# A change to a kernel

A Trainium2 kernel in raw Bass. Each change is traced through the code before it is run; then its result is given, and at the end why.

## The inputs

From the reference program:

~~~python
kernel_name = 'mk_conv_preact_d2_conv_nchw768_r2_e7c208'
~~~

The reference program's inputs, by name, type and shape:

~~~text
x: float32 [16, 384, 32, 32]
L0_conv_offset: float32 [48, 2]
~~~

## The kernel

This version passes the check below.

~~~python
import numpy as np
import concourse.bass as bass
from concourse import mybir
from contextlib import ExitStack
FP32 = mybir.dt.float32
FP16 = mybir.dt.float16
INT32 = mybir.dt.int32
ALU = mybir.AluOpType
ACT = mybir.ActivationFunctionType
AX = mybir.AxisListType
BATCH, CHANNELS, HEIGHT, WIDTH = 16, 384, 32, 32
PIXELS = HEIGHT * WIDTH
OFFSETS = 48
BIND = CHANNELS // OFFSETS
PX_SCALE = 64.0
CT = CHANNELS // 128
GROUP = CHANNELS // 32
EPS = 1e-5
TARGET = 512
ROUND = 12582912.0
FAR = 31.5
HALF_SCALE = 256.0
RING = 12
EXTRA = BATCH - RING
DEEP = 3
EARLY = 2
FAST = 9
TAPS_X, TAPS_Y = WIDTH, 6
MORE_LINKS = 33
CHUNKS = 8
LATE_PATCH = {4: (0, 1), 5: (2,), 6: (3,), 7: (4, 5)}
SUM_PAIRS = [(a, b) for a in range(CT) for b in range(CT) if abs(a - b) <= 1]
CLUSTER = 8
CLUSTERS = OFFSETS // CLUSTER
SP_CLUSTERS, ACT_CLUSTERS = (0, 5, 2), (4, 1, 3)
BY_TILE = (0, BATCH - 2, BATCH - 1)
G_IOTA, G_DX, G_DY, G_NEAR = 0, 48, 83, 92
G_ROW = G_NEAR + 44
G_COL = G_ROW + CHUNKS
G_SPAN = G_COL + 1
G_INSIDE = G_SPAN + WIDTH + 2
G_EYE = G_INSIDE + WIDTH + 2
G_SUM = G_EYE + 128
G_HAD = G_SUM + 128 * len(SUM_PAIRS)
G_END = G_HAD + 128
SPLIT = (1, 2)
HELD = {1: 4, 2: 3}
PLUS, MINUS, PLUS_TWO, MINUS_TWO = range(4)
def geometry_constants():
    g = np.zeros((128, G_END), np.float32)
    p = np.arange(128)
    yi, xi = p // WIDTH, p % WIDTH
    g[:, G_IOTA:G_IOTA + OFFSETS] = np.arange(OFFSETS)
    g[:, G_DX:G_DX + 32] = xi[:, None] - np.arange(32)[None]
    g[:, G_DX + 32:G_DX + 35] = [-1, 0, 1]
    g[:, G_DY:G_DY + 6] = yi[:, None] - np.arange(6)[None] + 1
    g[:, G_DY + 6:G_DY + 9] = [-1, 0, 1]
    g[:, G_NEAR:G_NEAR + 44] = np.abs(g[:, G_DX:G_DX + 44]) <= 1
    g[:, G_ROW:G_ROW + CHUNKS] = 4 * np.arange(CHUNKS)[None] + yi[:, None]
    g[:, G_COL] = xi
    g[:, G_SPAN:G_INSIDE] = np.arange(-1, WIDTH + 1)
    g[:, G_INSIDE + 1:G_INSIDE + 1 + WIDTH] = 1
    g[:, G_EYE:G_EYE + 128] = np.eye(128)
    for n, (a, b) in enumerate(SUM_PAIRS):
        g[:, G_SUM + 128 * n:G_SUM + 128 * (n + 1)] = (128 * b + p[:, None]) // GROUP == (128 * a + p[None]) // GROUP
    g[:, G_HAD:G_HAD + 128] = hadamard()
    return g
def hadamard():
    h = np.array([[1.0]], np.float32)
    while h.shape[0] < 128:
        h = np.block([[h, h], [h, -h]])
    return h
def hadamard_constants():
    h = hadamard() / HALF_SCALE
    return np.concatenate([h, -h, 2 * h, -2 * h], axis=1).astype(np.float16)
def place_of(i):
    return (i - EXTRA) % RING
def blocks_in(u):
    return (FAST - u + DEEP - 1) // DEEP
def build(nc, x_pad, offset, geo, had, out):
    ds = bass.ds
    x1_rows = nc.dram_tensor("x1_rows", [CHANNELS, BATCH * PIXELS], FP32).ap()
    stat_rows = nc.dram_tensor("stat_rows", [CHANNELS, BATCH * 2], FP32).ap()
    gn_rows = nc.dram_tensor("gn_rows", [CHANNELS, BATCH * 2], FP32).ap()
    x_bcp = x_pad[:, PIXELS:PIXELS + CHANNELS * PIXELS].rearrange("b (t c n) -> b c t n", t=CT, c=128)
    out_v = out.rearrange("b (t c) h w -> b c t (h w)", t=CT)
    ctx = ExitStack()
    with ctx:
        def sb(name, shape, dt=FP32):
            return ctx.enter_context(nc.sbuf_tensor(name, shape, dt))
        def sem(name):
            return ctx.enter_context(nc.semaphore(name))
        ring = sb("ring", [128, CT, RING, PIXELS])
        blk = sb("blk", [128, 2 * DEEP, PIXELS])
        other_a = sb("other_a", [128, PIXELS])
        parts = sb("parts", [128, 6, 2, PIXELS], FP16)
        geo_sb = sb("geo_sb", [128, G_END])
        had_sb = sb("had_sb", [128, 4, 128], FP16)
        first_w = sb("first_w", [128, 2, 128])
        beta = sb("beta", [128, BATCH])
        off_sb = sb("off_sb", [128, 2 * OFFSETS])
        rank = sb("rank", [128, OFFSETS])
        scrap = sb("scrap", [128, 4])
        count_f = sb("count_f", [128, 1])
        count_i = sb("count_i", [128, 1], INT32)
        sel = sb("sel", [128, FAST, 5])
        norm = sb("norm", [128, FAST, 2])
        view = sb("view", [128, FAST, CHUNKS + 1])
        place = sb("place", [128, FAST, 3], INT32)
        rows = sb("rows", [128, OFFSETS + CLUSTERS], INT32)
        halfstat = sb("halfstat", [128, 4, CT - 1, 2, 6])
        pivot = sb("pivot", [128, BATCH])
        sums = sb("sums", [128, 2, BATCH])
        stat = sb("stat", [128, CT, BATCH, 2])
        gn = sb("gn", [128, CT, BATCH, 2])
        tmp = sb("tmp", [128, 3, CT, BATCH])
        moment = sb("moment", [128, CT, 2, BATCH])
        blk_gn = sb("blk_gn", [128, FAST, 2])
        blk_half = sb("blk_half", [128, DEEP, 2, 6])
        blk_stat = sb("blk_stat", [128, DEEP, 2])
        early = parts[:, :, :, :].rearrange("p a b c -> p (a b c)").bitcast(FP32)
        wide = early[:, 0:OFFSETS * OFFSETS]
        flip = early[:, 0:2 * PIXELS].rearrange("p (u j c) -> p u j c", u=2, c=128)
        conv_w = early[:, OFFSETS * OFFSETS:OFFSETS * OFFSETS + FAST * TAPS_Y * TAPS_X]\
            .rearrange("p (k y x) -> p k y x", k=FAST, y=TAPS_Y)
        spare = OFFSETS * OFFSETS + FAST * TAPS_Y * TAPS_X
        px = early[:, spare:spare + 5 * OFFSETS].rearrange("p (v f) -> p v f", v=5)
        spare += 5 * OFFSETS
        wk = early[:, spare:spare + 6 * OFFSETS].rearrange("p (v f) -> p v f", v=6)
        spare += 6 * OFFSETS
        taps = early[:, spare:spare + FAST * 44].rearrange("p (k d) -> p k d", k=FAST)
        spare += FAST * 44
        place_f = early[:, spare:spare + FAST * 3].rearrange("p (k d) -> p k d", k=FAST)
        axes = EARLY * 2
        in_view = wk.rearrange("p v f -> p (v f)")[:, 0:axes * (WIDTH + 2)].rearrange("p (k a c) -> p k a c", k=EARLY, a=2)
        product = wk.rearrange("p v f -> p (v f)")[:, axes * (WIDTH + 2):axes * (2 * WIDTH + 2)]\
            .rearrange("p (k a c) -> p k a c", k=EARLY, a=2)
        tap3 = wk.rearrange("p v f -> p (v f)")[:, axes * (2 * WIDTH + 2):axes * (2 * WIDTH + 5)]\
            .rearrange("p (k a c) -> p k a c", k=EARLY, a=2)
        share = early[:, 2 * PIXELS:2 * PIXELS + axes * WIDTH].rearrange("p (k a c) -> p k a c", k=EARLY, a=2)
        aside = [other_a[:, :], early[:, 5 * PIXELS:6 * PIXELS]]
        ps = [ctx.enter_context(nc.psum_tensor(f"ps{n}", [128, 2, 512], FP32)) for n in range(4)]
        load_done = [sem(f"load_done{n}") for n in range(4)]
        const_in = sem("const_in")
        dve_link = sem("dve_link")
        stat_done = sem("stat_done")
        sum_stat_done = sem("sum_stat_done")
        rank_done = sem("rank_done")
        place_done = sem("place_done")
        exp_in = sem("exp_in")
        exp_done = sem("exp_done")
        conv_w_done = sem("conv_w_done")
        sum_in = sem("sum_in")
        sum_done = sem("sum_done")
        std_in = sem("std_in")
        std_done = sem("std_done")
        gn_done = sem("gn_done")
        x_in = [sem(f"x_in{u}") for u in range(DEEP)]
        shift_in = [sem(f"shift_in{u}") for u in range(DEEP)]
        gn_in = [sem(f"gn_in{k}") for k in range(FAST)]
        centred = sem("centred")
        slope_ready = sem("slope_ready")
        mean_share = sem("mean_share")
        partial_done = sem("partial_done")
        flipped = sem("flipped")
        flip_masked = sem("flip_masked")
        convolved = sem("convolved")
        x1_done = sem("x1_done")
        blk_stat_done = sem("blk_stat_done")
        blk_out = [sem(f"blk_out{u}") for u in range(DEEP)]
        xn_done = [sem(f"xn_done{t}") for t in range(CT)]
        first_w_done = sem("first_w_done")
        high_done = {t: sem(f"high_done{t}") for t in SPLIT}
        low_done = {t: sem(f"low_done{t}") for t in SPLIT}
        beta_in = sem("beta_in")
        product_done = {m: sem(f"product_done{m}") for m in (2, 0, 1)}
        result_done = {m: sem(f"result_done{m}") for m in (2, 0, 1)}
        store_done = [sem(f"store_done{u}") for u in range(2)]
        reload_done = sem("reload_done")
        patch_done = sem("patch_done")
        late_patch_done = sem("late_patch_done")
        stat_patched = sem("stat_patched")
        gn_out = sem("gn_out")
        stat_out = sem("stat_out")
        more_link = sem("more_link")
        more_placed = sem("more_placed")
        more_exp_in = sem("more_exp_in")
        more_exp_done = sem("more_exp_done")
        more_conv_w = sem("more_conv_w")
        more_in = sem("more_in")
        more_centred = sem("more_centred")
        more_flipped = sem("more_flipped")
        more_masked = sem("more_masked")
        more_convolved = sem("more_convolved")
        more_ready = sem("more_ready")
        more_out = sem("more_out")
        more_patched = sem("more_patched")
        block = ctx.enter_context(nc.Block())
        def bc(ap, shape):
            return ap.broadcast_to(shape)
        def scaled(n, t):
            return blk[:, 2 * (t - 1) + n % 2, :]
        spare_parts = blk[:, 4, :].bitcast(FP16).rearrange("p (a n) -> p a n", a=2)
        def part_of(n, t, part):
            if t == 1:
                return parts[:, n % HELD[1], part, :]
            if n % HELD[2] == 2:
                return spare_parts[:, part, :]
            return parts[:, HELD[1] + n % HELD[2], part, :]
        def low(eng, n, t):
            eng.wait_ge(high_done[t], n + 1)
            eng.tensor_tensor(part_of(n, t, 1), scaled(n, t), part_of(n, t, 0), ALU.subtract).then_inc(low_done[t], 1)
        def patch(eng, clusters, first, count, signal, ready=None):
            def row_of(n):
                return eng.value_load(rows[0:1, n:n + 1], min_val=0, max_val=CHANNELS - BIND)
            def fetch(f, row):
                tile, part = BIND * f // 128, BIND * f % 128
                eng.dma_start(ring[part:part + BIND, tile, 0:count, :],
                              x1_rows[ds(row, BIND), first * PIXELS:(first + count) * PIXELS]
                              .rearrange("c (b n) -> c b n", n=PIXELS)).then_inc(signal, 16)
            at = {}
            if ready is not None and first:
                at = {n: row_of(n) for cluster in clusters for n in (OFFSETS + cluster, *range(CLUSTER * cluster, CLUSTER * (cluster + 1)))}
            for cluster in clusters:
                members = range(CLUSTER * cluster, CLUSTER * (cluster + 1))
                if ready is None:
                    for f in members:
                        fetch(f, row_of(f))
                else:
                    with eng.If((at[OFFSETS + cluster] if at else row_of(OFFSETS + cluster)) < FAST * BIND):
                        rows_of = [at[f] if at else row_of(f) for f in members]
                        for f, row in zip(members, rows_of):
                            with eng.If(row < FAST * BIND):
                                ready()
                                fetch(f, row)
        def fast_blocks_out(eng):
            for u in range(DEEP):
                eng.wait_ge(blk_out[u], 32 * blocks_in(u))
        def patch_kept(eng, clusters, active):
            with eng.If(active > FAST):
                eng.wait_ge(more_out, 32 * (OFFSETS - FAST))
                fast_blocks_out(eng)
                patch(eng, clusters, EXTRA, RING, more_patched)
                eng.wait_ge(more_patched, 16 * OFFSETS)
            patch(eng, clusters, EXTRA, RING, patch_done, lambda: fast_blocks_out(eng))
        def fetch_gn(eng, k):
            at = eng.value_load(place[0:1, k, 0:1], min_val=0, max_val=CHANNELS - BIND)
            eng.dma_start(blk_gn[:, k, :], gn_rows[ds(at, BIND), :].rearrange("c (b k) -> b c k", k=2)).then_inc(gn_in[k], 16)
        @block.sync
        def _(sp):
            sp.dma_start(off_sb[:, :], bc(offset.rearrange("(a f) k -> a (f k)", a=1), [128, 2 * OFFSETS])).then_inc(const_in, 16)
            sp.dma_start(geo_sb[:, :], geo).then_inc(const_in, 16)
            sp.dma_start(had_sb[:, :, :], had.rearrange("p (s n) -> p s n", s=4)).then_inc(const_in, 16)
            def fetch_shifted(k):
                at = sp.value_load(place[0:1, k, 2:3], min_val=1, max_val=PIXELS * (CHANNELS - BIND + 2) - 1)
                if k >= DEEP:
                    sp.wait_ge(flipped, k - DEEP + 1)
                sp.dma_start(blk[:, DEEP + k % DEEP, :],
                             x_pad[:, ds(at, BIND * PIXELS)].rearrange("b (c n) -> b c n", c=BIND)).then_inc(shift_in[k % DEEP], 16)
            def fetch_plain(k):
                at = sp.value_load(place[0:1, k, 1:2], min_val=PIXELS, max_val=PIXELS * (CHANNELS - BIND + 1))
                if k >= DEEP:
                    sp.wait_ge(blk_out[k % DEEP], 32 * (k // DEEP))
                sp.dma_start(blk[:, k % DEEP, :],
                             x_pad[:, ds(at, BIND * PIXELS)].rearrange("b (c n) -> b c n", c=BIND)).then_inc(x_in[k % DEEP], 16)
            for i in range(BATCH):
                if i >= 4:
                    sp.wait_ge(load_done[i % 4], 16 * (i // 4))
                if i >= RING:
                    sp.wait_ge(stat_done, i - RING + 1)
                    sp.wait_ge(sum_stat_done, i - RING + 1)
                sp.dma_start(ring[:, :, place_of(i), :], x_bcp[i]).then_inc(load_done[i % 4], 16)
                if i == RING - 1:
                    sp.wait_ge(place_done, 1)
                    for k in range(EARLY):
                        fetch_shifted(k)
            for k in range(EARLY, DEEP + EARLY):
                fetch_shifted(k)
            for k in range(DEEP):
                fetch_plain(k)
            sp.wait_ge(gn_done, 1)
            sp.dma_start(gn_rows.rearrange("(t c) n -> c t n", t=CT), gn[:, :, :, :].rearrange("c t b k -> c t (b k)")).then_inc(gn_out, 16)
            sp.wait_ge(gn_out, 16)
            for k in range(EARLY):
                fetch_gn(sp, k)
            for k in range(DEEP + EARLY, FAST + 2):
                if k < FAST:
                    fetch_gn(sp, k)
                    fetch_shifted(k)
                fetch_plain(k - 2)
            active = sp.value_load(count_i[0:1, 0:1], min_val=0, max_val=OFFSETS)
            with sp.If(active > FAST):
                for u in range(DEEP):
                    sp.wait_ge(blk_out[u], 32 * blocks_in(u))
                with sp.Fori(FAST, OFFSETS) as k:
                    m = k - FAST
                    sp.wait_ge(more_placed, 1)
                    sp.sem_clear(more_placed)
                    c_at = sp.value_load(place[0:1, 0, 0:1], min_val=0, max_val=CHANNELS - BIND)
                    x_at = sp.value_load(place[0:1, 0, 1:2], min_val=PIXELS, max_val=PIXELS * (CHANNELS - BIND + 1))
                    s_at = sp.value_load(place[0:1, 0, 2:3], min_val=1, max_val=PIXELS * (CHANNELS - BIND + 2) - 1)
                    sp.dma_start(blk[:, 0, :], x_pad[:, ds(x_at, BIND * PIXELS)].rearrange("b (c n) -> b c n", c=BIND)).then_inc(more_in, 16)
                    sp.dma_start(blk[:, DEEP, :], x_pad[:, ds(s_at, BIND * PIXELS)].rearrange("b (c n) -> b c n", c=BIND)).then_inc(more_in, 16)
                    sp.dma_start(blk_gn[:, 0, :], gn_rows[ds(c_at, BIND), :].rearrange("c (b k) -> b c k", k=2)).then_inc(more_in, 16)
                    sp.wait_ge(more_ready, m + 1)
                    sp.dma_start(x1_rows[ds(k * BIND, BIND), :].rearrange("c (b n) -> b c n", b=BATCH), blk[:, 0, :]).then_inc(more_out, 16)
                    sp.dma_start(stat_rows[ds(c_at, BIND), :].rearrange("c (b k) -> b c k", k=2), blk_stat[:, 0, :]).then_inc(more_out, 16)
            def stored(n):
                return 16 * sum(CT if i in BY_TILE else 1 for i in range(n % 2, n + 1, 2))
            def store(n):
                i = n + EXTRA
                if n >= 2:
                    sp.wait_ge(store_done[n % 2], stored(n - 2))
                if n in BY_TILE:
                    for t in (2, 0, 1):
                        sp.wait_ge(result_done[t], n + 1)
                        sp.dma_start(out_v[i % BATCH][:, t, :], ring[:, t, place_of(i), :]).then_inc(store_done[n % 2], 16)
                else:
                    for t in (2, 0, 1):
                        sp.wait_ge(result_done[t], n + 1)
                    sp.dma_start(out_v[i % BATCH], ring[:, :, place_of(i), :]).then_inc(store_done[n % 2], 16)
            def reload(j):
                sp.wait_ge(store_done[j % 2], stored(j))
                sp.dma_start(ring[:, :, j, :], x_bcp[j]).then_inc(reload_done, 16)
            patch_kept(sp, SP_CLUSTERS, active)
            for n in range(BATCH):
                if n in (1, EXTRA):
                    reload(n - 1)
                store(n)
                if 1 < n < EXTRA:
                    reload(n - 1)
                if n in LATE_PATCH:
                    if n == min(LATE_PATCH):
                        with sp.If(active > FAST):
                            sp.wait_ge(reload_done, 16 * EXTRA)
                            patch(sp, range(CLUSTERS), 0, EXTRA, more_patched)
                            sp.wait_ge(more_patched, 16 * 2 * OFFSETS)
                    patch(sp, LATE_PATCH[n], 0, EXTRA, late_patch_done, lambda: sp.wait_ge(reload_done, 16 * EXTRA))
            for n in range(BATCH - 2, BATCH):
                sp.wait_ge(store_done[n % 2], stored(n))
        @block.gpsimd
        def _(pool):
            def leave(k, u):
                c_at = pool.value_load(place[0:1, k, 0:1], min_val=0, max_val=CHANNELS - BIND)
                pool.wait_ge(x1_done, k + 1)
                pool.dma_start(x1_rows[BIND * k:BIND * (k + 1), :].rearrange("c (b n) -> b c n", b=BATCH), blk[:, u, :]).then_inc(blk_out[u], 16)
                pool.wait_ge(blk_stat_done, k + 1)
                pool.dma_start(stat_rows[ds(c_at, BIND), :].rearrange("c (b k) -> b c k", k=2), blk_stat[:, u, :]).then_inc(blk_out[u], 16)
            image = [128, HEIGHT, WIDTH]
            for k in range(EARLY):
                pool.wait_ge(slope_ready, k + 1)
                pool.tensor_tensor(aside[k].rearrange("p (y x) -> p y x", y=HEIGHT),
                                   bc(share[:, k, 1, :].rearrange("p (y o) -> p y o", o=1), image),
                                   bc(share[:, k, 0, :].rearrange("p (o x) -> p o x", o=1), image), ALU.mult).then_inc(mean_share, 1)
            pool.wait_ge(rank_done, 1)
            pool.wait_ge(place_done, 1)
            pool.wait_ge(stat_out, 16)
            for k in range(FAST):
                leave(k, k % DEEP)
            active = pool.value_load(count_i[0:1, 0:1], min_val=0, max_val=OFFSETS)
            fast_blocks_out(pool)
            with pool.If(active > FAST):
                pool.wait_ge(more_out, 32 * (OFFSETS - FAST))
            pool.dma_start(stat[:, :, :, :].rearrange("p t b k -> p t (b k)"),
                          stat_rows.rearrange("(t c) n -> c t n", t=CT)).then_inc(stat_patched, 16)
        @block.scalar
        def _(act):
            act.wait_ge(exp_in, 1)
            act.activation(taps[:, :, :], taps[:, :, :], ACT.Exp, scale=-2.0).then_inc(exp_done, 1)
            for i in range(BATCH):
                act.wait_ge(load_done[i % 4], 16 * (i // 4 + 1))
                image = ring[:, CT - 1, place_of(i), :]
                if i >= 1:
                    act.wait_ge(sum_stat_done, i)
                act.activation(pivot[:, i:i + 1], image[:, 0:1], ACT.Copy)
                act.activation(aside[0], image, ACT.Identity,
                               bias=image[:, 0:1], scale=-1.0, accum_out=sums[:, 0, i:i + 1])
                act.activation(aside[1], image, ACT.Square,
                               bias=image[:, 0:1], scale=-1.0, accum_out=sums[:, 1, i:i + 1]).then_inc(sum_stat_done, 1)
                k = i - RING
                if 0 <= k < EARLY:
                    act.wait_ge(conv_w_done, 1)
                    act.wait_ge(flipped, k + 1)
                    for j in range(CHUNKS):
                        last = act.activation(flip[:, k, j, :], ps[k][:, j // 4, 128 * (j % 4):128 * (j % 4 + 1)],
                                              ACT.Copy, scale=view[:, k, j:j + 1])
                    last.then_inc(flip_masked, 1)
            act.wait_ge(std_in, 1)
            act.activation(tmp[:, 1, :, :], tmp[:, 1, :, :], ACT.Sqrt).then_inc(std_done, 1)
            def centre(k, u):
                act.wait_ge(shift_in[u], 16 * (k // DEEP + 1))
                act.wait_ge(gn_in[k], 16)
                act.activation(blk[:, DEEP + u, :], blk[:, DEEP + u, :], ACT.Identity,
                               bias=blk_gn[:, k, 0:1], scale=1.0).then_inc(centred, 1)
            act.wait_ge(gn_done, 1)
            act.dma_start(stat_rows.rearrange("(t c) n -> c t n", t=CT), stat[:, :, :, :].rearrange("c t b k -> c t (b k)")).then_inc(stat_out, 16)
            act.wait_ge(gn_out, 16)
            for k in range(EARLY, DEEP + EARLY):
                fetch_gn(act, k)
            for k in range(EARLY, FAST):
                centre(k, k % DEEP)
            active = act.value_load(count_i[0:1, 0:1], min_val=0, max_val=OFFSETS)
            with act.If(active > FAST):
                with act.Fori(FAST, OFFSETS) as k:
                    m = k - FAST
                    act.wait_ge(more_exp_in, m + 1)
                    act.activation(taps[:, 0:1, :], taps[:, 0:1, :], ACT.Exp, scale=-2.0).then_inc(more_exp_done, 1)
                    act.wait_ge(more_in, 48 * m + 48)
                    act.activation(blk[:, DEEP, :], blk[:, DEEP, :], ACT.Identity,
                                   bias=blk_gn[:, 0, 0:1], scale=1.0).then_inc(more_centred, 1)
            patch_kept(act, ACT_CLUSTERS, active)
            act.wait_ge(std_in, 2)
            act.activation(tmp[:, 1, :, :], tmp[:, 1, :, :], ACT.Sqrt).then_inc(std_done, 1)
            act.wait_ge(gn_done, 2)
            def weigh_first(n):
                if n >= 2:
                    act.wait_ge(product_done[2], n - 1)
                act.activation(first_w[:, n % 2, :], geo_sb[:, G_HAD:G_HAD + 128], ACT.Copy,
                               scale=gn[:, 0, (n + EXTRA) % BATCH, 0:1]).then_inc(first_w_done, 1)
            def normalise(n, t):
                i = n + EXTRA
                if n >= 2:
                    act.wait_ge(low_done[t], n - 1)
                act.activation(scaled(n, t), ring[:, t, place_of(i), :], ACT.Identity,
                               bias=gn[:, t, i % BATCH, 1:2], scale=gn[:, t, i % BATCH, 0:1]).then_inc(xn_done[t], 1)
            def high(n, t):
                if n >= HELD[t]:
                    act.wait_ge(product_done[1 if t == 1 else 0], n - HELD[t] + 1)
                act.wait_ge(xn_done[t], n + 1)
                act.activation(part_of(n, t, 0), scaled(n, t), ACT.Copy).then_inc(high_done[t], 1)
            act.wait_ge(patch_done, 16 * FAST)
            for n in range(BATCH):
                if n == RING:
                    act.wait_ge(late_patch_done, 16 * FAST)
                weigh_first(n)
                for t in SPLIT:
                    normalise(n, t)
                for t in SPLIT:
                    high(n, t)
        @block.tensor
        def _(pe):
            pe.wait_ge(const_in, 48)
            def group_sums(count, bank, values):
                pe.wait_ge(sum_in, count)
                for n, (a, b) in enumerate(SUM_PAIRS):
                    rhs = values(b)
                    width = rhs.shape[-1]
                    last = pe.matmul(ps[0][:, bank, width * a:width * (a + 1)],
                                     geo_sb[:, G_SUM + 128 * n:G_SUM + 128 * (n + 1)], rhs,
                                     start=(n == 0), stop=(n == len(SUM_PAIRS) - 1))
                last.then_inc(sum_done, 1)
            eye = geo_sb[:, G_EYE:G_EYE + 128]
            def transpose_block(pixels, shifted):
                for j in range(CHUNKS):
                    last = pe.transpose(pixels[:, j // 4, 128 * (j % 4):128 * (j % 4 + 1)],
                                        shifted[:, 128 * j:128 * (j + 1)], eye)
                return last
            def convolve_block(sums, pixels, weights):
                for bank in range(2):
                    seen = 16 * bank
                    for j in range(3 * bank, 3 * bank + 5):
                        lo = max(4 * j - 1, 16 * bank)
                        hi = min(4 * j + 5, 16 * bank + 16)
                        for a, b in ((lo, seen), (seen, hi)):
                            if a < b:
                                last = pe.matmul(sums[:, bank, 32 * (a - 16 * bank):32 * (b - 16 * bank)],
                                                 pixels[:, j, :], weights[:, a - (4 * j - 1):b - (4 * j - 1), :],
                                                 start=(j == 3 * bank), stop=(j == 3 * bank + 4 and b == hi))
                        seen = hi
                return last
            def transposes(k):
                if k < EARLY:
                    pe.wait_ge(shift_in[k], 16)
                else:
                    pe.wait_ge(centred, k - EARLY + 1)
                if k >= 2:
                    pe.wait_ge(flip_masked, k - 1)
                transpose_block(ps[k % 2], blk[:, DEEP + k % DEEP, :]).then_inc(flipped, 1)
            def convolve(k):
                pe.wait_ge(flip_masked, k + 1)
                if 2 <= k < 2 + EARLY:
                    pe.wait_ge(partial_done, k - 1)
                elif k >= 2:
                    pe.wait_ge(x1_done, k - 1)
                convolve_block(ps[2 + k % 2], flip[:, k % 2], conv_w[:, k]).then_inc(convolved, 1)
            pe.wait_ge(conv_w_done, 1)
            for k in range(EARLY):
                transposes(k)
            for k in range(EARLY):
                convolve(k)
            group_sums(1, 0, lambda b: stat[:, b, :, 0])
            group_sums(2, 1, lambda b: moment[:, b, 1, :])
            pe.wait_ge(gn_done, 1)
            transposes(EARLY)
            for k in range(EARLY, FAST):
                if k + 1 < FAST:
                    transposes(k + 1)
                convolve(k)
            pe.wait_ge(rank_done, 1)
            active = pe.value_load(count_i[0:1, 0:1], min_val=0, max_val=OFFSETS)
            with pe.If(active > FAST):
                pe.wait_ge(x1_done, FAST)
                with pe.Fori(FAST, OFFSETS) as k:
                    m = k - FAST
                    pe.wait_ge(more_centred, m + 1)
                    transpose_block(ps[0], blk[:, DEEP, :]).then_inc(more_flipped, 1)
                    pe.wait_ge(more_masked, m + 1)
                    pe.wait_ge(more_conv_w, m + 1)
                    convolve_block(ps[2], flip[:, 1], conv_w[:, 0]).then_inc(more_convolved, 1)
            group_sums(3, 0, lambda b: moment[:, b, :, :].rearrange("p k b -> p (k b)"))
            pe.wait_ge(gn_done, 2)
            pe.matmul(ps[3][:, 1, 0:BATCH], geo_sb[:, G_HAD:G_HAD + 128], gn[:, 0, :, 1],
                      start=True, stop=True).then_inc(beta_in, 1)
            def split_product(n, t, sign, ends):
                for part in range(2):
                    for h in range(2):
                        last = pe.matmul(ps[n % 4][:, h, :], had_sb[:, sign, :], part_of(n, t, part)[:, 512 * h:512 * (h + 1)],
                                         start=False, stop=ends and part == 1, skip_group_check=True)
                return last
            def all_three(n):
                pe.wait_ge(first_w_done, n + 1)
                if n >= 4:
                    pe.wait_ge(result_done[1], n - 3)
                for h in range(2):
                    pe.matmul(ps[n % 4][:, h, :], first_w[:, n % 2, :], ring[:, 0, place_of(n + EXTRA), 512 * h:512 * (h + 1)],
                              start=True, stop=False, skip_group_check=True)
                pe.wait_ge(low_done[1], n + 1)
                split_product(n, 1, PLUS, False)
                pe.wait_ge(low_done[2], n + 1)
                split_product(n, 2, MINUS, True).then_inc(product_done[2], 1)
            def last_again(n):
                pe.wait_ge(result_done[2], n + 1)
                split_product(n, 2, PLUS_TWO, True).then_inc(product_done[0], 1)
            def middle_again(n):
                pe.wait_ge(result_done[0], n + 1)
                split_product(n, 1, MINUS_TWO, True).then_inc(product_done[1], 1)
            for n in range(BATCH + 2):
                if n < BATCH:
                    all_three(n)
                if 1 <= n <= BATCH:
                    last_again(n - 1)
                if n >= 2:
                    middle_again(n - 2)
        @block.vector
        def _(dve):
            links = [0]
            def link(ins):
                links[0] += 1
                ins.then_inc(dve_link, 1)
                dve.wait_ge(dve_link, links[0])
            dve.wait_ge(const_in, 48)
            iota = geo_sb[:, G_IOTA:G_IOTA + OFFSETS]
            off_v = off_sb[:, :].rearrange("p (f k) -> p k f", k=2)
            o, rnd = wk[:, 0:2, :], px[:, 1:3, :]
            link(dve.tensor_scalar(o, off_v, PX_SCALE, 64.0, ALU.mult, ALU.min))
            link(dve.tensor_scalar(o, o, -64.0, None, ALU.max))
            link(dve.tensor_scalar(wk[:, 2:4, :], o, ROUND, None, ALU.add))
            link(dve.tensor_scalar(rnd, wk[:, 2:4, :], ROUND, None, ALU.subtract))
            link(dve.tensor_tensor(px[:, 3:5, :], o, rnd, ALU.subtract))
            dve.tensor_copy(px[:, 0, :], iota)
            link(dve.tensor_tensor(wk[:, 4:6, :], rnd, rnd, ALU.mult))
            link(dve.tensor_scalar(wk[:, 4:6, :], wk[:, 4:6, :], FAR * FAR, None, ALU.is_lt))
            link(dve.tensor_tensor(wk[:, 0, :], wk[:, 4, :], wk[:, 5, :], ALU.mult))
            link(dve.tensor_reduce(count_f[:, :], wk[:, 0, :], AX.X, ALU.add))
            dve.tensor_copy(count_i[:, :], count_f[:, :])
            link(dve.scalar_tensor_tensor(wk[:, 1, :], wk[:, 0, :], -float(OFFSETS), iota, ALU.mult, ALU.add))
            wide_v = wide.rearrange("p (f g) -> p f g", f=OFFSETS)
            full = [128, OFFSETS, OFFSETS]
            link(dve.tensor_tensor(wide_v, bc(wk[:, 1:2, :], full),
                                   bc(wk[:, 1, :].rearrange("p (f o) -> p f o", o=1), full), ALU.is_lt))
            link(dve.tensor_reduce(rank[:, :], wide_v, AX.X, ALU.add))
            link(dve.tensor_scalar(wk[:, 0, :], rank[:, :], float(BIND), None, ALU.mult))
            link(dve.tensor_reduce(wk[:, 1, 0:CLUSTERS], wk[:, 0, :].rearrange("p (a b) -> p a b", b=CLUSTER), AX.X, ALU.min))
            dve.tensor_copy(rows[:, 0:OFFSETS], wk[:, 0, :])
            dve.tensor_copy(rows[:, OFFSETS:], wk[:, 1, 0:CLUSTERS]).then_inc(rank_done, 1)
            def slot_parameters(slot_ids, n, link, placed, exp_in, exp_done, exp_count, weighed):
                keep = slice(0, n)
                shape = [128, n, OFFSETS]
                hit = wide[:, 0:n * OFFSETS].rearrange("p (k f) -> p k f", k=n)
                pick = wide[:, n * OFFSETS:2 * n * OFFSETS].rearrange("p (k f) -> p k f", k=n)
                rank_v = rank[:, :].rearrange("p (o f) -> p o f", o=1)
                link(dve.tensor_tensor(hit, bc(rank_v, shape), bc(slot_ids, shape), ALU.is_equal))
                for v in range(5):
                    link(dve.tensor_tensor(pick, hit, bc(px[:, v:v + 1, :], shape), ALU.mult))
                    link(dve.tensor_reduce(sel[:, keep, v], pick, AX.X, ALU.add))
                f, dx, dy = sel[:, keep, 0:1], sel[:, keep, 1:2], sel[:, keep, 2:3]
                link(dve.tensor_scalar(place_f[:, keep, 0:1], f, float(BIND), None, ALU.mult))
                link(dve.tensor_scalar(place_f[:, keep, 1:2], f, float(BIND * PIXELS), float(PIXELS), ALU.mult, ALU.add))
                link(dve.scalar_tensor_tensor(place_f[:, keep, 2:3], dy, -float(WIDTH), dx, ALU.mult, ALU.subtract))
                link(dve.tensor_scalar(place_f[:, keep, 2:3], place_f[:, keep, 2:3], 1.0 - PIXELS, PIXELS - 1.0, ALU.max, ALU.min))
                link(dve.tensor_tensor(place_f[:, keep, 2:3], place_f[:, keep, 2:3], place_f[:, keep, 1:2], ALU.add))
                dve.tensor_copy(place[:, keep, :], place_f[:, keep, :]).then_inc(placed, 1)
                link(dve.tensor_tensor(taps[:, keep, 0:35], bc(geo_sb[:, G_DX:G_DX + 35].rearrange("p (o d) -> p o d", o=1), [128, n, 35]),
                                       bc(sel[:, keep, 3:4], [128, n, 35]), ALU.add))
                link(dve.tensor_tensor(taps[:, keep, 35:44], bc(geo_sb[:, G_DY:G_DY + 9].rearrange("p (o d) -> p o d", o=1), [128, n, 9]),
                                       bc(sel[:, keep, 4:5], [128, n, 9]), ALU.add))
                dve.tensor_tensor(taps[:, keep, :], taps[:, keep, :], taps[:, keep, :], ALU.mult).then_inc(exp_in, 1)
                link(dve.tensor_tensor(view[:, keep, 0:CHUNKS], bc(geo_sb[:, G_ROW:G_ROW + CHUNKS].rearrange("p (o d) -> p o d", o=1), [128, n, CHUNKS]),
                                       bc(dy, [128, n, CHUNKS]), ALU.subtract))
                link(dve.tensor_tensor(view[:, keep, CHUNKS:], bc(geo_sb[:, G_COL:G_COL + 1].rearrange("p (o d) -> p o d", o=1), [128, n, 1]),
                                       dx, ALU.subtract))
                link(dve.tensor_scalar(view[:, keep, :], view[:, keep, :], 15.5, None, ALU.subtract))
                link(dve.tensor_tensor(view[:, keep, :], view[:, keep, :], view[:, keep, :], ALU.mult))
                link(dve.tensor_scalar(view[:, keep, :], view[:, keep, :], 256.0, None, ALU.is_lt))
                link(dve.tensor_tensor(view[:, keep, 0:CHUNKS], view[:, keep, 0:CHUNKS], bc(view[:, keep, CHUNKS:], [128, n, CHUNKS]), ALU.mult))
                dve.wait_ge(exp_done, exp_count)
                link(dve.tensor_tensor(taps[:, keep, :], taps[:, keep, :],
                                       bc(geo_sb[:, G_NEAR:G_NEAR + 44].rearrange("p (o d) -> p o d", o=1), [128, n, 44]), ALU.mult))
                link(dve.tensor_reduce(norm[:, keep, 0:1], taps[:, keep, 32:35], AX.X, ALU.add))
                link(dve.tensor_reduce(norm[:, keep, 1:2], taps[:, keep, 41:44], AX.X, ALU.add))
                link(dve.reciprocal(norm[:, keep, :], norm[:, keep, :]))
                link(dve.tensor_tensor(taps[:, keep, 0:32], taps[:, keep, 0:32], bc(norm[:, keep, 0:1], [128, n, 32]), ALU.mult))
                link(dve.tensor_tensor(taps[:, keep, 35:41], taps[:, keep, 35:41], bc(norm[:, keep, 1:2], [128, n, 6]), ALU.mult))
                link(dve.tensor_tensor(conv_w[:, keep, :, :],
                                       bc(taps[:, keep, 35:41].rearrange("p k (y o) -> p k y o", o=1), [128, n, 6, 32]),
                                       bc(taps[:, keep, 0:32].rearrange("p k (o x) -> p k o x", o=1), [128, n, 6, 32]), ALU.mult))
                dve.tensor_copy(norm[:, keep, :], norm[:, keep, :]).then_inc(weighed, 1)
            def slot_ids(k, n):
                return geo_sb[:, ds(G_IOTA + k, n)].rearrange("p (k o) -> p k o", o=1)
            slot_parameters(slot_ids(0, FAST), FAST, link, place_done, exp_in, exp_done, 1, conv_w_done)
            def combine(i):
                dve.wait_ge(stat_done, i + 1)
                for t in range(CT - 1):
                    last = dve.bn_aggr(stat[:, t, i, :], halfstat[:, i % 4, t, :, :].rearrange("p h s -> p (h s)"))
                return last
            for i in range(BATCH):
                dve.wait_ge(load_done[i % 4], 16 * (i // 4 + 1))
                for t in range(CT - 1):
                    for h in range(2):
                        last = dve.bn_stats(halfstat[:, i % 4, t, h, :], ring[:, t, place_of(i), 512 * h:512 * (h + 1)])
                last.then_inc(stat_done, 1)
                if i >= 1:
                    combine(i - 1)
            link(combine(BATCH - 1))
            dve.wait_ge(sum_stat_done, BATCH)
            deviation, second_moment = tmp[:, 1, 0, :], tmp[:, 2, 0, :]
            link(dve.tensor_scalar(deviation, sums[:, 0, :], 1.0 / PIXELS, None, ALU.mult))
            dve.tensor_tensor(stat[:, CT - 1, :, 0], pivot[:, :], deviation, ALU.subtract)
            link(dve.tensor_tensor(second_moment, deviation, deviation, ALU.mult))
            link(dve.scalar_tensor_tensor(stat[:, CT - 1, :, 1], sums[:, 1, :], 1.0 / PIXELS, second_moment, ALU.mult, ALU.subtract))
            def early_shares():
                keep, shape = slice(0, EARLY), [128, EARLY, 2, WIDTH]
                wide_shape = [128, EARLY, 2, WIDTH + 2]
                def const(at):
                    return bc(geo_sb[:, at:at + WIDTH + 2].rearrange("p (k a c) -> p k a c", k=1, a=1), wide_shape)
                link(dve.tensor_tensor(in_view, const(G_SPAN), bc(sel[:, keep, 1:3].rearrange("p k (a o) -> p k a o", o=1), wide_shape), ALU.subtract))
                link(dve.tensor_scalar(in_view, in_view, 15.5, None, ALU.subtract))
                link(dve.tensor_tensor(in_view, in_view, in_view, ALU.mult))
                link(dve.tensor_scalar(in_view, in_view, 256.0, None, ALU.is_lt))
                dve.tensor_tensor(tap3[:, :, 0, :], taps[:, keep, 32:35], bc(norm[:, keep, 0:1], [128, EARLY, 3]), ALU.mult)
                dve.tensor_tensor(tap3[:, :, 1, :], taps[:, keep, 41:44], bc(norm[:, keep, 1:2], [128, EARLY, 3]), ALU.mult)
                link(dve.tensor_tensor(in_view, in_view, const(G_INSIDE), ALU.mult))
                for d in range(3):
                    link(dve.tensor_tensor(product if d else share, in_view[:, :, :, d:d + WIDTH], bc(tap3[:, :, :, d:d + 1], shape), ALU.mult))
                    if d:
                        link(dve.tensor_tensor(share, share, product, ALU.add))
            mean, var = stat[:, :, :, 0], stat[:, :, :, 1]
            group_mean, variance, rstd = (tmp[:, n, :, :] for n in range(3))
            first_moment, second_moment = moment[:, :, 0, :], moment[:, :, 1, :]
            def centre_moments():
                link(dve.tensor_tensor(first_moment, mean, group_mean, ALU.subtract))
                link(dve.tensor_tensor(second_moment, first_moment, first_moment, ALU.mult))
                dve.tensor_tensor(second_moment, second_moment, var, ALU.add).then_inc(sum_in, 1)
            dve.memset(scrap[:, 0:1], 0.0).then_inc(sum_in, 1)
            early_shares()
            dve.wait_ge(sum_done, 1)
            by_tile = [ps[0][:, bank, 0:CT * BATCH].rearrange("p (t b) -> p t b", t=CT) for bank in range(2)]
            link(dve.tensor_scalar(group_mean, by_tile[0], 1.0 / GROUP, None, ALU.mult))
            centre_moments()
            dve.wait_ge(sum_done, 2)
            dve.tensor_scalar(variance, by_tile[1], 1.0 / GROUP, EPS, ALU.mult, ALU.add).then_inc(std_in, 1)
            dve.tensor_scalar(gn[:, :, :, 0], group_mean, -1.0, None, ALU.mult)
            dve.wait_ge(std_done, 1)
            link(dve.reciprocal(gn[:, :, :, 1], variance))
            dve.memset(scrap[:, 1:2], 0.0).then_inc(gn_done, 1)
            def mask_pixels(pixels, shifted, k):
                return dve.tensor_tensor(pixels, shifted[:, :, :].rearrange("p a (j c) -> p (a j) c", c=128),
                                         bc(view[:, k, 0:CHUNKS].rearrange("p (j o) -> p j o", o=1), [128, CHUNKS, 128]), ALU.mult)
            def add_displaced(x1, sums, rstd):
                return dve.scalar_tensor_tensor(x1, sums[:, :, :].rearrange("p a n -> p (a n)"), rstd, x1, ALU.mult, ALU.add)
            def mask_block(k):
                dve.wait_ge(flipped, k + 1)
                if k >= 2:
                    dve.wait_ge(convolved, k - 1)
                mask_pixels(flip[:, k % 2], ps[k % 2], k).then_inc(flip_masked, 1)
            def partial(k):
                u = k % DEEP
                dve.wait_ge(convolved, k + 1)
                dve.wait_ge(x_in[u], 16 * (k // DEEP + 1))
                return add_displaced(blk[:, u, :], ps[2 + k % 2], blk_gn[:, k, 1:2])
            def finish(k):
                u = k % DEEP
                dve.wait_ge(x1_done, k + 1)
                for h in range(2):
                    last = dve.bn_stats(blk_half[:, u, h, :], blk[:, u, 512 * h:512 * (h + 1)])
                link(last)
                dve.bn_aggr(blk_stat[:, u, :], blk_half[:, u, :, :].rearrange("p h s -> p (h s)")).then_inc(blk_stat_done, 1)
            for k in range(EARLY):
                dve.wait_ge(gn_in[k], 16)
                dve.tensor_scalar(share[:, k, 0, :], share[:, k, 0, :], blk_gn[:, k, 0:1], blk_gn[:, k, 1:2],
                                  ALU.mult, ALU.mult).then_inc(slope_ready, 1)
                partial(k).then_inc(partial_done, 1)
            mask_block(EARLY)
            for k in range(EARLY):
                dve.wait_ge(mean_share, k + 1)
                dve.wait_ge(partial_done, k + 1)
                dve.tensor_tensor(blk[:, k, :], blk[:, k, :], aside[k], ALU.add).then_inc(x1_done, 1)
                finish(k)
                if k == 0:
                    mask_block(EARLY + 1)
            for k in range(EARLY, FAST):
                if EARLY + 1 < k + 1 < FAST:
                    mask_block(k + 1)
                partial(k).then_inc(x1_done, 1)
                finish(k)
            active = dve.value_load(count_i[0:1, 0:1], min_val=0, max_val=OFFSETS)
            with dve.If(active > FAST):
                dve.wait_ge(convolved, FAST)
                for u in range(DEEP):
                    dve.wait_ge(blk_out[u], 32 * blocks_in(u))
                with dve.Fori(FAST, OFFSETS) as k:
                    m = k - FAST
                    step = [0]
                    def more(ins):
                        step[0] += 1
                        ins.then_inc(more_link, 1)
                        dve.wait_ge(more_link, MORE_LINKS * m + step[0])
                    slot_parameters(slot_ids(k, 1), 1, more, more_placed, more_exp_in, more_exp_done, m + 1, more_conv_w)
                    dve.wait_ge(more_flipped, m + 1)
                    mask_pixels(flip[:, 1], ps[0], 0).then_inc(more_masked, 1)
                    dve.wait_ge(more_convolved, m + 1)
                    more(add_displaced(blk[:, 0, :], ps[2], blk_gn[:, 0, 1:2]))
                    for h in range(2):
                        last = dve.bn_stats(blk_half[:, 0, h, :], blk[:, 0, 512 * h:512 * (h + 1)])
                    more(last)
                    dve.memset(scrap[:, 2:3], 0.0)
                    dve.bn_aggr(blk_stat[:, 0, :], blk_half[:, 0, :, :].rearrange("p h s -> p (h s)")).then_inc(more_ready, 1)
                    dve.wait_ge(more_out, 32 * m + 32)
                    dve.memset(scrap[:, 3:4], 0.0)
                    assert step[0] == MORE_LINKS, step[0]
            dve.wait_ge(stat_patched, 16)
            centre_moments()
            dve.wait_ge(sum_done, 3)
            by_tile = ps[0][:, 0, 0:2 * CT * BATCH].rearrange("p (t k b) -> p t k b", t=CT, k=2)
            shift, square = rstd, first_moment
            link(dve.tensor_scalar(shift, by_tile[:, :, 0, :], 1.0 / GROUP, None, ALU.mult))
            dve.tensor_scalar(variance, by_tile[:, :, 1, :], 1.0 / GROUP, EPS, ALU.mult, ALU.add)
            link(dve.tensor_tensor(square, shift, shift, ALU.mult))
            dve.tensor_tensor(variance, variance, square, ALU.subtract).then_inc(std_in, 1)
            link(dve.tensor_tensor(group_mean, group_mean, shift, ALU.add))
            dve.wait_ge(std_done, 2)
            link(dve.reciprocal(rstd, variance))
            scale, bias = gn[:, :, :, 0], gn[:, :, :, 1]
            dve.tensor_scalar(scale[:, 0, :], rstd[:, 0, :], 1.0 / float(np.sqrt(TARGET)), None, ALU.mult)
            link(dve.tensor_scalar(scale[:, 1:CT, :], rstd[:, 1:CT, :], HALF_SCALE / float(np.sqrt(TARGET)), None, ALU.mult))
            dve.scalar_tensor_tensor(bias, group_mean, -1.0, scale, ALU.mult, ALU.mult).then_inc(gn_done, 1)
            dve.wait_ge(beta_in, 1)
            link(dve.tensor_copy(beta[:, :], ps[3][:, 1, 0:BATCH]))
            def result(n, m):
                i = n + EXTRA
                dve.wait_ge(product_done[m], n + 1)
                dve.scalar_tensor_tensor(ring[:, m, place_of(i), :], ps[n % 4][:, :, :].rearrange("p a n -> p (a n)"),
                                         beta[:, i % BATCH:i % BATCH + 1], ring[:, m, place_of(i), :],
                                         ALU.add, ALU.add).then_inc(result_done[m], 1)
            for t in SPLIT:
                low(dve, 0, t)
            for n in range(BATCH + 2):
                if n + 1 < BATCH:
                    low(dve, n + 1, 1)
                if n < BATCH:
                    result(n, 2)
                if n + 1 < BATCH:
                    low(dve, n + 1, 2)
                if 1 <= n <= BATCH:
                    result(n - 1, 0)
                if n >= 2:
                    result(n - 2, 1)
def kernel(x, L0_conv_offset):
    import concourse.bacc as bacc
    from concourse.bass_utils import run_bass_kernel_spmd
    x = np.ascontiguousarray(x)
    x_pad = np.zeros((BATCH, (CHANNELS + 2) * PIXELS), x.dtype)
    x_pad[:, PIXELS:PIXELS * (CHANNELS + 1)] = x.reshape(BATCH, -1)
    arrays = {"x_pad": x_pad, "offset": np.ascontiguousarray(L0_conv_offset),
              "geo": geometry_constants(), "had": hadamard_constants()}
    nc = bacc.Bacc("TRN2", target_bir_lowering=False, num_devices=1)
    args = [nc.dram_tensor(name, a.shape, mybir.dt.from_np(a.dtype), kind="ExternalInput").ap() for name, a in arrays.items()]
    out = nc.dram_tensor("out", (BATCH, CHANNELS, HEIGHT, WIDTH), FP32, kind="ExternalOutput").ap()
    build(nc, *args, out)
    r = run_bass_kernel_spmd(nc, [arrays], core_ids=[0])
    return r.results[0]["out"]
~~~

## The check

Each version is built for the chip and then run in the instruction-level simulator with its race detector on. The run must end, and the outputs must be finite and agree with the reference within bounds. A version can fail by a data race, a semaphore race, a deadlock, NaN or inf, wrong values, a read of memory that it has not written, or a refusal by the build. The simulator fills memory that was never written with NaN and refuses most reads of bytes that still belong to an earlier tile.

## Change 1, to the kernel above

~~~diff
--- before.py
+++ after.py
@@ -46,6 +46,7 @@
 SPLIT = (1, 2)
 HELD = {1: 4, 2: 3}
 PLUS, MINUS, PLUS_TWO, MINUS_TWO = range(4)
+POOL_LOW = range(3, BATCH, 2)
 def geometry_constants():
     g = np.zeros((128, G_END), np.float32)
     p = np.arange(128)
@@ -209,6 +210,8 @@
             return parts[:, HELD[1] + n % HELD[2], part, :]
         def low(eng, n, t):
             eng.wait_ge(high_done[t], n + 1)
+            if n and t == 2:
+                eng.wait_ge(low_done[t], n)
             eng.tensor_tensor(part_of(n, t, 1), scaled(n, t), part_of(n, t, 0), ALU.subtract).then_inc(low_done[t], 1)
         def patch(eng, clusters, first, count, signal, ready=None):
             def row_of(n):
@@ -363,6 +366,10 @@
                 pool.wait_ge(more_out, 32 * (OFFSETS - FAST))
             pool.dma_start(stat[:, :, :, :].rearrange("p t b k -> p t (b k)"),
                           stat_rows.rearrange("(t c) n -> c t n", t=CT)).then_inc(stat_patched, 16)
+            for n in POOL_LOW:
+                if n >= HELD[2]:
+                    pool.wait_ge(product_done[0], n - HELD[2] + 1)
+                low(pool, n, 2)
         @block.scalar
         def _(act):
             act.wait_ge(exp_in, 1)
@@ -769,7 +776,7 @@
                     low(dve, n + 1, 1)
                 if n < BATCH:
                     result(n, 2)
-                if n + 1 < BATCH:
+                if n + 1 < BATCH and n + 1 not in POOL_LOW:
                     low(dve, n + 1, 2)
                 if 1 <= n <= BATCH:
                     result(n - 1, 0)
~~~

### Trace

1. The diff, hunk by hunk.
 - `POOL_LOW = range(3, BATCH, 2)`: the values 3, 5, 7, 9, 11, 13, 15.
 - In `low`: a new wait `low_done[t] >= n` for n > 0 and t == 2. The subtract and its increment are unchanged.
 - On gpsimd: after the `stat_patched` DMA, a loop over POOL_LOW waits on `product_done[0]` and calls `low(pool, n, 2)`. It reads `scaled(n, 2)` (blk slot 2 + n%2) and `part_of(n, 2, 0)`, and writes `part_of(n, 2, 1)` (parts[4], parts[5] or blk slot 4).
 - On vector: `low(dve, n + 1, 2)` is skipped for those indices.

2. Are all 16 tile-2 subtracts still done, each once? Vector does 0 before its loop, then 1 and 2, then even indices 4 to 14. Pool does 3, 5, ..., 15. That makes 9 + 7 = 16, so `low_done[2]` reaches 16, the value PE needs at n=15.

3. Is the operand mix legal on Pool? All three operands are in SBUF: fp32 blk, fp16 part, fp16 output, all starting at partition 0. The Trainium skill's GPSIMD page bars only PSUM and says the ordinary elementwise path computes in fp32, so the rounding at the output is the same fp16 store. Pool's existing `mean_share` multiply already uses the instruction. Nothing printed refuses it.

4. Can two engines' increments of `low_done[2]` come in the wrong order? Without the new wait, Pool's 3 and Vector's 4 could swap. Now Pool's 3 waits for value 3 (subtracts 0, 1, 2 complete), and Vector's 4 waits for value 4, which only Pool's 3 can supply. At the end Pool's 15 waits for 15, supplied by Vector's 14. Vector's 1 and 2 wait for their predecessor too. Each value k therefore names subtract k-1 alone. Closed by `eng.wait_ge(low_done[t], n)`.

5. Is the output slot free when Pool writes it? For n=3, 3%3=0 gives parts[4] part 1, last written by Vector's 0 and read by PE in `all_three(0)` and `last_again(0)`. Pool waits `product_done[0] >= 1`, attached to the last matmul of `last_again(0)`, and the Trainium skill's PSUM page says matmuls complete in program order. For n=5, blk slot 4: the wait is 3, so `last_again(2)` is done. For n=15, parts[4] again: the wait is 13, so `last_again(12)` is done. The old writer is ordered through `low_done`.

6. Are the inputs ready, and not overwritten early? `high_done[2] >= n + 1` follows ACT's `xn_done` wait, so both the scaled image and the high part have landed. Scaled slot 3 holds n=3 and is rewritten by `normalise(5, 2)`, which waits `low_done[2] >= 4`: that is Pool's 3. Part 0 of parts[4] is rewritten by `high(6, 2)` after `product_done[0] >= 4`, and `last_again(3)` follows `all_three(3)`, which waited `low_done[2] >= 4`. Both reads are protected.

7. What of the earlier users of these bytes? Pool once wrote `aside[1]`, which aliases parts[5], and its `leave` DMAs read blk slots 0 to 2. Vector read `aside[1]` long before its first low, and Pool inherits that through `low_done`. `fast_blocks_out(pool)` waits for all the block stores before the loop. In the rare path `more_out` is waited as well. No stale access remains.

8. Does the removed Vector work take a needed order with it? `result(3, 2)` overwrites ring tile 2 and waits `product_done[2] >= 4`. That needs `low_done[2] >= 4`, hence Pool's 3, hence `high_done` and `normalise(3, 2)`. The read of the ring is still ordered before the write.

9. Can the new waits form a cycle? Take Vector at loop n=3: `low(4, 1)` needs ACT's image 4, whose `normalise(4, 2)` needs `low_done[2] >= 3`, already met. `result(3, 2)` needs Pool's 3, which needs `last_again(0)`, which needs `result(0, 2)` from loop 0. Then `low(dve, 4, 2)` needs value 4, already implied by `result(3, 2)`. At n=4, `low(5, 1)` needs `normalise(5, 2)`, needing Pool's 3: met. At n=14, `low(15, 1)` needs Pool's 13, and that needs `last_again(10)` and Vector's 12, both earlier. At n=15, `result(15, 2)` needs Pool's 15, which needs Vector's 14 from loop 13 and `last_again(12)`. Every edge points backward.

10. Does Pool reach its loop? It waits only for block stores and issues the `stat` DMA before any low; that DMA feeds `centre_moments` and so ACT. Its descriptors do not depend on the later waits. The start is not circular.

11. Weighing: nothing found. The riskiest access is Pool's write of the reused low part, closed by `pool.wait_ge(product_done[0], n - HELD[2] + 1)`. The shared increment is closed by the new `low_done` wait. The forecast is a pass.

Verdict before the run: it passes the check (chance of passing: 93 in 100).

### Result

The version passed the check. It also gave the right result on a Trainium2 chip.

## Why change 1 passed

A near version failed with a semaphore race:

~~~text
SemaphoreRace: Pool (I-3409) increments semaphore 152:low_done2 from 3 to 4 and is not ordered after PE (I-5179)'s wait for it >= 3, which can be met by DVE (I-6120) (incremented it to 3) and also by this update: on hardware the wait may pass after either.
~~~

From that version to this one:

~~~diff
--- before.py
+++ after.py
@@ -211,4 +211,6 @@
         def low(eng, n, t):
             eng.wait_ge(high_done[t], n + 1)
+            if n and t == 2:
+                eng.wait_ge(low_done[t], n)
             eng.tensor_tensor(part_of(n, t, 1), scaled(n, t), part_of(n, t, 0), ALU.subtract).then_inc(low_done[t], 1)
         def patch(eng, clusters, first, count, signal, ready=None):
~~~

Moving odd tile-2 subtracts to Pool gives `low_done[2]` two incrementing engines, so PE's count could stop naming a particular subtract. That is where this change could most easily have broken.

In the near version, subtract 3 on Pool waited for `product_done[0]` at 1 and `high_done[2]` at 4. The latter goes back through ACT to `normalise(3, 2)`, which needs only `low_done[2]` at 2. Nothing there ordered it after Vector's subtract 2, or after PE's wait for 3. Its increment could therefore meet PE's wait for 3, which is `pe.wait_ge(low_done[2], n + 1)` at n=2, while subtract 2 was unfinished. The message states this race: DVE "incremented it to 3", and Pool's update from 3 to 4 could meet the same wait. Mapping the ids to subtracts 2 and 3 is read from the code, and fits those values.

`eng.wait_ge(low_done[t], n)` makes subtract 3 wait for value 3, which then needs subtracts 0, 1 and 2. Every later tile-2 subtract likewise waits for its predecessor, so the value n + 1 means subtract n is done. The rule, that an increment which a wait did not count must be ordered after that wait or after the increments it counted, fits the message. The low-part buffer reuse is held separately by `pool.wait_ge(product_done[0], n - HELD[2] + 1)`.

The trace in hindsight. Step 4 decided it: it closes the shared counter with the added wait, and the near run confirms that this wait was needed.

Step 4 names a wrong pair: "Pool's 3 and Vector's 4 could swap". Vector's 4 is issued after `result(3, 2)`, which waits for `product_done[2]` at 4 and so for `low_done[2]` at 4. The first exposed pair is Vector's 2 and Pool's 3, at PE's wait for 3.

Step 10 says Pool "waits only for block stores". Before the new loop it also waits on `slope_ready`, `rank_done`, `place_done`, `stat_out`, `x1_done` and `blk_stat_done`. Its finding that the start is not circular stands.

The check's pass settles the legality doubt of step 3 and the deadlock doubt of step 9 for the simulator; the chip's right result is separate evidence.

To carry over. When some iterations of a counted producer move to a second engine, check for each consumer wait that does not count the moved iteration's increment that this increment is ordered after the wait or after the increments it counted. Ordering through buffer-reuse semaphores may reach back only to an older iteration, as it did here.
